# A change to a kernel

A Trainium2 kernel in raw Bass. Each change is traced through the code before it is run; then its result is given, and at the end why.

## The inputs

The reference program's inputs, by name, type and shape:

~~~text
dense_ctx: float32 [2048, 16]
ids: int32 [2048, 40]
tbl_0: float32 [125000, 64]
tbl_1: float32 [1000, 64]
tbl_2: float32 [12500, 64]
tbl_3: float32 [1000, 64]
tbl_4: float32 [125000, 64]
tbl_5: float32 [1250, 64]
tbl_6: float32 [125000, 64]
tbl_7: float32 [1250, 64]
tbl_8: float32 [1000, 64]
tbl_9: float32 [1000, 64]
tbl_10: float32 [1000, 64]
tbl_11: float32 [1000, 64]
tbl_12: float32 [1000, 64]
tbl_13: float32 [1000, 64]
tbl_14: float32 [1000, 64]
tbl_15: float32 [1250, 64]
tbl_16: float32 [1250, 64]
tbl_17: float32 [12500, 64]
tbl_18: float32 [1000, 64]
tbl_19: float32 [1000, 64]
tbl_20: float32 [1250, 64]
tbl_21: float32 [1000, 64]
tbl_22: float32 [1000, 64]
tbl_23: float32 [1250, 64]
tbl_24: float32 [12500, 64]
tbl_25: float32 [12500, 64]
tbl_26: float32 [12500, 64]
tbl_27: float32 [1250, 64]
tbl_28: float32 [1000, 64]
tbl_29: float32 [1000, 64]
tbl_30: float32 [12500, 64]
tbl_31: float32 [1250, 64]
tbl_32: float32 [12500, 64]
tbl_33: float32 [1250, 64]
tbl_34: float32 [1250, 64]
tbl_35: float32 [1250, 64]
tbl_36: float32 [1250, 64]
tbl_37: float32 [1250, 64]
tbl_38: float32 [1250, 64]
tbl_39: float32 [1250, 64]
W_top1: float32 [796, 512]
b_top1: float32 [512]
W_top2: float32 [512, 256]
b_top2: float32 [256]
W_top3: float32 [256, 1]
L0_rec_W: float32 [780, 64, 64]
~~~

## The kernel

This version passes the check below. Parts that the changes do not touch are left out, as marked.

~~~python
import concourse.bass as bass
from concourse import mybir
from contextlib import ExitStack
import itertools
BATCH, FIELDS, DIM = 2048, 40, 64
PAIRS = FIELDS * (FIELDS - 1) // 2
DENSE, H1, H2 = 16, 512, 256
P = 128
CB = 512
CHUNKS = BATCH // CB
SUB = CB // P
T = FIELDS // 2
FT = 4
FF = 2 * FT
ROW_REST = 4
ROW_RING = 3
REDUCE_LAG = 3
VECTOR_RING = 2
VECTOR_EVERY = 5
VECTOR_SPACE = 8
POOL_RING = 2
POOL_EVERY = 5
LEVELS = (32, 16, 8, 4, 2, 1)
TILE = 32
TILES = P // TILE
SUMB = 2
PRING = 6
LAG = 4
UBUF = 3
GRING = 4
SLOT = 4
WRING = 7
PIECE_RING = 3
HUB = FT
SWAP = T
EARLY = 9
EARLY_EVERY = 2
ZTWO = 2
EMB_RING = 14
TSTEPS = T // 2
M1, M2 = H1 // P, H2 // P
TOP_GROUPS = M1 + M2 + 1
TOP_EVERY = 6
TRANSPOSE_LEAD = 2
LANDING = 9
FIELD_STEPS = 4.2
FIRST_PART = 48
SECOND_CHUNK = 130
def pair(i, j):
    return i * FIELDS - i * (i + 1) // 2 + (j - i - 1)
def field(t, half):
    return 2 * HUB + 1 - half if t == SWAP else 2 * t + half
def make_columns():
# ... lines 54 to 68 left out
def banks_of(step):
    return (step[1], step[1] + 1) if step[0] == "half" else (HUB, HUB) if step[0] == "hub" else (step[2], step[2])
def moving(step, h, e):
    if step[0] == "half":
        return step[1] + h if h != e else step[2 + h]
    return step[1 + 2 * h + e] if step[0] == "hub" else step[1]
def fields_of(step, h, e):
    return field(moving(step, h, e), h), field(banks_of(step)[h], e)
RUNS = {0: (((6, 0, 5), (4, 5, 6), (6, 6, 8)), ((7, 0, 6), (5, 6, 8))),
        1: (((4, 0, 4), (2, 4, 5), (0, 5, 6), (2, 6, 8)), ((5, 0, 4), (3, 4, 6), (1, 6, 8)))}
AGAINST = {0: range(FF), 1: [f % FT for f in range(FF)]}
ROW_TILES = list(range(FT, T)) + [0, 1]
def runs_of(t):
    return RUNS[t] if t in RUNS else tuple(((2 * t + h, 0, FF),) for h in (0, 1))
def row_pairs(t):
    out, seen = [], set()
    for runs in runs_of(t):
        for at, first, last in runs:
            for f in AGAINST.get(t, range(FF))[first:last]:
                new = f != at and (at, f) not in seen and (f, at) not in seen and (t not in RUNS or f < at or f == at + 1)
                seen.add((at, f))
                out.append((at, f) if new else None)
    return out
def tiles_used(step):
    if step[0] == "two":
        return tiles_used(step[1]) + tiles_used(step[2])
    if step[0] == "row":
        return sorted({at // 2 for runs in runs_of(step[1]) for at, _, _ in runs})
    tiles = {*banks_of(step), *(moving(step, h, e) for h in (0, 1) for e in (0, 1))}
    return sorted({HUB if t == SWAP else t for t in tiles})
COLUMN_STEPS = make_columns()
ROW_STEPS = [("row", t, s) for t in [1, 0] + ROW_TILES[:-2] for s in range(SUB)]
N_COLUMNS = len(COLUMN_STEPS)
PARTS = 2
def make_whole():
    steps, rows = [], list(ROW_STEPS)
    every = (N_COLUMNS - ROW_REST) / len(rows)
    for m, step in enumerate(COLUMN_STEPS):
        while rows and m >= (len(ROW_STEPS) - len(rows)) * every:
            assert max(tiles_used(rows[0])) <= max(max(tiles_used(x)) for x in COLUMN_STEPS[:m + 1])
            steps.append(rows.pop(0))
        steps.append(step)
    assert not rows
    return steps
def make_first():
# ... lines 114 to 116 left out
        rows = [("row", x[1], q * SUB // PARTS + x[2] // PARTS) for x in ROW_STEPS if x[2] % PARTS == 0]
# ... lines 118 to 125 left out
    return steps
def spread(columns, rows):
    every = (len(columns) + 1) / (len(rows) + 1)
    out = []
    for m in range(len(columns) + 1):
        count = len(rows) if m == len(columns) else min(len(rows), int((m + 1) / every))
        out += rows[sum(x[0] == "row" for x in out):count]
        out += columns[m:m + 1]
    return out
WHOLE = make_whole()
FIRST = make_first()
N = len(WHOLE)
assert len(FIRST) == N
STEPS = [FIRST] + [WHOLE] * (CHUNKS - 1)
COLUMNS = [[n for n, s in enumerate(steps) if s[0] != "row"] for steps in STEPS]
ROWS = [[n for n, s in enumerate(steps) if s[0] == "row"] for steps in STEPS]
assert all(len(x) == N_COLUMNS // (PARTS if c == 0 else 1) * (PARTS if c == 0 else 1) for c, x in enumerate(COLUMNS))
GROUPS = 2
LAST_GROUP = GROUPS - 1
ROW_BLOCK = 2 * GROUPS
ROW_BLOCKS = -(-len(ROW_TILES) * 2 * FF // P)
ZG = ROW_BLOCK + ROW_BLOCKS
LAST_BLOCK = ZG - 1
DENSE_ROW = len(ROW_TILES) * 2 * FF - (ROW_BLOCKS - 1) * P
LASTK = DENSE_ROW + DENSE
assert LASTK <= P
H2_BLOCK = 2
def parts(c):
    return range(PARTS) if c == 0 else range(1)
def samples(c, q):
    width = CB // len(parts(c))
    return slice(q * width, (q + 1) * width)
def blocks_of(c, q):
    count = SUB // len(parts(c))
    return range(q * count, (q + 1) * count)
def part_of(c, n):
    return n * len(parts(c)) // N
def stream(c, q):
    return q if c == 0 else PARTS - 1 + c
STREAMS = stream(CHUNKS - 1, 0) + 1
WSLOTS = N_COLUMNS // SLOT
assert WSLOTS * SLOT == N_COLUMNS
def column_of(c, n):
    return len(parts(c)) * COLUMNS[c].index(n) % N_COLUMNS
def slot_of(c, n):
    return stream(c, part_of(c, n)) * WSLOTS + column_of(c, n) // SLOT
def make_pieces():
    out = []
    for c in range(CHUNKS):
        for n in ROWS[c]:
            x = stream(c, part_of(c, n)), STEPS[c][n][1]
            if x not in out:
                out.append(x)
    return out
PIECES = make_pieces()
PIECE = {x: i for i, x in enumerate(PIECES)}
def piece_of(c, n):
    return PIECE[stream(c, part_of(c, n)), STEPS[c][n][1]]
SLOT_DONE = {slot_of(c, n): c * N + n for c in range(CHUNKS) for n in COLUMNS[c]}
PIECE_DONE = {piece_of(c, n): c * N + n for c in range(CHUNKS) for n in ROWS[c]}
def make_loads():
    out = [(SLOT_DONE.get(x - WRING, -1), 2 * x / WRING, "slot", x) for x in range(STREAMS * WSLOTS)]
    out += [(PIECE_DONE.get(x - PIECE_RING, -1), 2 * x / PIECE_RING - 1, "piece", x) for x in range(len(PIECES))]
    return [x[2:] for x in sorted(out)]
LOADS = make_loads()
Z_FIRST = (0, P // 2)
assert Z_FIRST[1] % (SUMB * PARTS) == 0
def group_at(m):
    return max(g for g in range(GROUPS) if Z_FIRST[g] <= m)
def make_places():
    out, count = [], [0] * GROUPS
    for m, step in enumerate(COLUMN_STEPS):
        g = group_at(m)
        sums = []
        for halves in (((0, 0), (0, 1)), ((1, 0), (1, 1))):
            k = count[g]
            count[g] += 1
            sums += [(h, e, e, k % TILES, k // TILES) for h, e in halves]
        out.append(sums)
    assert max(count) <= P
    return out
PLACES = make_places()
Z_LAST = {}
for m, sums in enumerate(PLACES):
    for h, e, bank, cg, r in sums:
        Z_LAST[group_at(m), bank, cg] = m, h, e
def make_batches():
    out = []
    for c in range(CHUNKS):
        width = len(parts(c))
        batches = []
        for q in parts(c):
            for g in range(GROUPS):
                end = Z_FIRST[g + 1] if g < LAST_GROUP else N_COLUMNS
                for m in range(Z_FIRST[g], end, SUMB * width):
                    batches.append((q, g, range(m, min(m + SUMB * width, end))))
        out.append(batches)
    return out
BATCHES = make_batches()
SUMS_BEFORE = [sum(len(BATCHES[x]) for x in range(c)) for c in range(CHUNKS)]
def last_product(c, j):
    q, _, columns = BATCHES[c][j]
    return (q * N_COLUMNS + columns[-1]) // len(parts(c))
PRODUCT_SUMMED = {}
# ... lines 230 to 233 left out
Z_GROUPS = {}
for c in range(CHUNKS):
    for j, (q, g, _) in enumerate(BATCHES[c]):
        Z_GROUPS[c, g, q] = j
Z_ORDER = list(Z_GROUPS)
TOPS = [(1, m, ZG) for m in range(M1)] + [(2, m, M1) for m in range(M2)] + [(3, 0, M2)]
assert len(TOPS) == TOP_GROUPS
def make_needs():
    needs = {}
    for c in range(CHUNKS):
        for n, s in enumerate(STEPS[c]):
            for t in tiles_used(s):
                needs.setdefault((c, part_of(c, n), t // 2), n)
    return needs
NEEDS = make_needs()
def make_emb_last():
    out = {}
    for c in range(CHUNKS):
        for n, step in enumerate(STEPS[c]):
            for t in tiles_used(step):
                out[c, t // 2] = c * N + n
    return out
EMB_LAST = make_emb_last()
def emb_at(c, t):
    return (c * TSTEPS + t // 2) % EMB_RING * 2 + t % 2
def emb_before(c, i):
    x = c * TSTEPS + i - EMB_RING
    return EMB_LAST[divmod(x, TSTEPS)] if x >= 0 else None
def last_batch_step(c, j):
    return c * N + COLUMNS[c][last_product(c, j)] + LAG
def make_top_steps():
    out = []
    for c in range(1, CHUNKS):
        batches = [j for j in range(len(BATCHES[c])) if j % TOP_EVERY == 0]
        out += [last_batch_step(c, j) for j in batches[:TOP_GROUPS]]
    return out
TOP_STEPS = make_top_steps()
def make_reducers():
    rows = [c * N + n for c in range(CHUNKS) for n in ROWS[c]]
    early = [x for x in rows if x < N // PARTS and max(tiles_used(FIRST[x])) <= EARLY]
    on_vector = set(early[EARLY_EVERY - 1::EARLY_EVERY])
    on_vector.update([x for x in rows if x < N and x not in early][VECTOR_EVERY - 1::VECTOR_EVERY])
    for at in TOP_STEPS:
        on_vector.update([x for x in rows if x <= at and x // N == at // N][-VECTOR_RING:])
    others = [x for x in rows if x >= N and x not in on_vector]
    on_pool = set(others[POOL_EVERY - 1::POOL_EVERY])
    return [x for x in rows if x not in on_vector and x not in on_pool], sorted(on_vector), sorted(on_pool)
ON_SCALAR, ON_VECTOR, ON_POOL = make_reducers()
def reduced_in(c, which):
    return sum(x < (c + 1) * N for x in which)
def issue_step(c, q, f):
    if c == 0 and q == 0:
        return 0
    i, j = f // 4, f % 4
    here = NEEDS[c, q, i]
    before = NEEDS[c, q, i - 1] if i else here - 4
    in_time = c * N + before + j * (here - before) / 4 - 14
    steady = SECOND_CHUNK + FIELD_STEPS * ((c - 1) * FIELDS + f) if c else FIRST_PART + FIELD_STEPS / PARTS * f
    return max(1, int(min(in_time, steady)))
TRANSPOSES = [(c, i, q) for c in range(CHUNKS) for q in parts(c) for i in range(TSTEPS)]
TURN_OF = {x: n for n, x in enumerate(TRANSPOSES)}
# ... lines 295 to 308 left out
GATHERS, RING_USE, GATHERED = make_gathers()
RING_ORDER = list(RING_USE)
def make_order():
# ... lines 312 to 324 left out
    sums = [(c, j) for c in range(CHUNKS) for j in range(len(BATCHES[c]))]
    tops = []
    reduces, turns = [], []
    def add_sum():
        at, j = sums.pop(0)
        out.append(("sum", at, j))
        q, g, _ = BATCHES[at][j]
        if Z_GROUPS[at, g, q] == j:
            out.append(("copy z", at, g, q))
        return at, j
    for c in range(CHUNKS):
        for n in range(N):
# ... lines 337 to 344 left out
            while reduces and reduces[0][0] <= c * N + n:
                _, at, r = reduces.pop(0)
                out.append(("reduce", at, r))
                if c * N + n >= at * N + ROWS[at][-1] and not any(x[1] == at for x in reduces):
                    turns += [(c * N + n + LAG, at, x) for x in (0, 1)]
            while turns and turns[0][0] <= c * N + n:
                out.append(("turn",) + turns.pop(0)[1:])
            while sums and sums[0][0] * N + COLUMNS[sums[0][0]][last_product(*sums[0])] + LAG <= c * N + n:
                at, j = add_sum()
                if j == len(BATCHES[at]) - 1:
                    tops = [("top", at, group) for group in range(TOP_GROUPS)]
                elif tops and j % TOP_EVERY == 0:
                    out.append(tops.pop(0))
    out += [("reduce", at, r) for _, at, r in reduces]
    while sums:
# ... lines 360 to 365 left out
ORDER = make_order()
def make_pool_order():
    out = [(issue_step(c, q, 2 * t + e), "gather", c, q, t, e) for c, q, t in GATHERS for e in (0, 1)]
    for x in ON_POOL:
        place = max([i for i, o in enumerate(out) if o[0] <= x + 1], default=-1) + 1
        out.insert(place, (x + 1, "reduce", x))
    return [o[1:] for o in out]
POOL_ORDER = make_pool_order()
USES = [o for o in ORDER if o[0] in ("pairs", "transpose", "turn", "top")]
BUFFER = {o: i % UBUF for i, o in enumerate(USES)}
BEFORE = {o: USES[i - UBUF] if i >= UBUF else None for i, o in enumerate(USES)}
Z_COPIES = [o[1:] if o[0] == "copy z" else (o[1], ROW_BLOCK + 2 * o[2], 0) for o in ORDER if o[0] in ("copy z", "turn")]
Z_COPY = {x: i + 1 for i, x in enumerate(Z_COPIES)}
def pair_tower(nc, ids, tables, w_pairs, w_rows, dense, w1, b1, w2, b2, w3, y):
    f32 = mybir.dt.float32
    i32, u32 = mybir.dt.int32, mybir.dt.uint32
    ALU = mybir.AluOpType
    ACT = mybir.ActivationFunctionType
    ctx = ExitStack()
    with ctx:
        def sb(name, shape, dt=f32):
            return ctx.enter_context(nc.sbuf_tensor(name, shape, dt))
        def sem(name):
            return ctx.enter_context(nc.semaphore(name))
# ... lines 390 to 397 left out
        row_prod = sb("row_prod", [P, ROW_RING, 2, FF * DIM])
        row_prod_p = sb("row_prod_p", [P, POOL_RING, 2, FF * DIM])
        row_prod_v = sb("row_prod_v", [P, VECTOR_RING, 2, FF * DIM])
        row_sums = sb("row_sums", [P, 2, SUB, ROW_BLOCKS * P])
        z = sb("z", [P, ZG + ZTWO, CB])
        h1 = sb("h1", [P, M1, CB])
        h2 = z[:, H2_BLOCK:H2_BLOCK + M2, :]
        ysb = h1[0:1, 0, :]
        w12s = sb("w12s", [P, 2, ZG, P])
        w3s = sb("w3s", [P, M2])
        b1s = sb("b1s", [P, M1])
        b2s = sb("b2s", [P, M2])
        ident = sb("ident", [P, P])
        band = sb("band", [P, 2 * TILE - 1])
        u = ctx.enter_context(nc.psum_tensor("u", [P, UBUF, 2, CB], f32))
        zacc = ctx.enter_context(nc.psum_tensor("zacc", [P, 2, CB], f32))
        index_loaded = sem("index_loaded")
        rest_loaded = sem("rest_loaded")
        small_loaded = sem("small_loaded")
        w12_loaded = [sem(f"w12_loaded{i}") for i in (0, 1)]
        dense_loaded = sem("dense_loaded")
        ident_made = sem("ident_made")
        band_made = sem("band_made")
        sums_cleared = sem("sums_cleared")
# ... lines 422 to 435 left out
        z_copied = sem("z_copied")
        top_ready = sem("top_ready")
        top_copied = sem("top_copied")
        out_stored = sem("out_stored")
        block = ctx.enter_context(nc.Block())
        def z_blocks(c, q, count=1):
            first = q + (ZG * (c % 2) if q < ZTWO else 0)
            return z[:, first:first + count, :]
        @block.sync
        def _(sp):
            first = len(blocks_of(0, 0)) * FIELDS
            sp.dma_start(index[:, 0:first], ids[:, 0:first]).then_inc(index_loaded, 16)
            for i, (kind, x) in enumerate(LOADS):
                if i == WRING + PIECE_RING:
                    sp.dma_start(index[:, first:], ids[:, first:]).then_inc(rest_loaded, 16)
                if kind == "slot":
                    if x >= WRING:
                        sp.wait_ge(u_ready, SLOT_DONE[x - WRING] + 1)
                    sp.dma_start(weights[:, x % WRING, :, :], w_pairs[x % WSLOTS, :, :, :]).then_inc(w_loaded[x % WRING], 16)
                else:
                    if x >= PIECE_RING:
                        sp.wait_ge(u_ready, PIECE_DONE[x - PIECE_RING] + 1)
                    sp.dma_start(row_weights[:, x % PIECE_RING, :], w_rows[ROW_TILES.index(PIECES[x][1]), :, :]
                                 ).then_inc(piece_loaded[x % PIECE_RING], 16)
        @block.gpsimd
        def _(pool):
            pool.memset(ident[:, :], 0.0).then_inc(ident_made, 1)
            pool.wait_ge(ident_made, 1)
            pool.affine_select(out=ident[:, :], in_=ident[:, :], compare_op=ALU.not_equal, fill=1.0, base=0,
                               pattern=[[-1, P]], channel_multiplier=1).then_inc(ident_made, 1)
            pool.wait_ge(index_loaded, 16)
            def gather(c, q, t, e):
                if (c, q, t, e) == (0, 1, 0, 0):
                    pool.wait_ge(rest_loaded, 16)
                if e == 0 and t < FT:
                    if c >= 2 and t == 0:
                        pool.wait_ge(prod_ready, (c - 2) * N + ROWS[c - 2][-1] + 1)
                    if c >= 2:
                        pool.wait_ge(rows_transposed, TURN_OF[c - 2, t // 2, len(parts(c - 2)) - 1] + 1)
                elif e == 0 and RING_USE[c, q, t] >= GRING:
                    at, part, tile = RING_ORDER[RING_USE[c, q, t] - GRING]
                    pool.wait_ge(rows_transposed, TURN_OF[at, tile // 2, part] + 1)
                if issue_step(c, q, 2 * t + e):
                    pool.wait_ge(prod_ready, issue_step(c, q, 2 * t + e))
                for s in blocks_of(c, q):
                    col = (c * SUB + s) * FIELDS + 2 * t + e
                    if t < FT:
                        to = first_fields[:, c % 2, s, t * P + e * DIM:t * P + (e + 1) * DIM]
                        done = first_gathered[t]
                    else:
                        to = gathered[:, RING_USE[c, q, t] % GRING, s, e * DIM:(e + 1) * DIM]
                        done = rows_gathered[RING_USE[c, q, t] % GRING]
                    pool.indirect_dma_start(
                        out=to, out_offset=None, in_=tables[2 * t + e],
                        in_offset=bass.IndirectOffsetOnAxis(ap=index[:, col:col + 1].bitcast(u32), axis=0),
                    ).then_inc(done, 16)
            def reduce_row(at):
                c, n = divmod(at, N)
                r = ON_POOL.index(at)
                pool.wait_ge(prod_ready, at + 1)
                if c >= 2 and at == min(x for x in ON_POOL if x >= c * N):
                    pool.wait_ge(rows_turned, 2 * (c - 1))
                _, t, s = STEPS[c][n]
                q = 2 * ROW_TILES.index(t) * FF
                x = row_prod_p[:, r % POOL_RING, :, :].rearrange("p h (f d) -> p (h f) d", d=DIM)
                for i, width in enumerate(LEVELS):
                    if i:
                        pool.wait_ge(halved, r * (len(LEVELS) - 1) + i)
                    last = i == len(LEVELS) - 1
                    to = row_sums[:, c % 2, s, q:q + 2 * FF].unsqueeze(2) if last else x[:, :, 0:width]
                    nc.gpsimd.tensor_tensor(to, x[:, :, 0:width], x[:, :, width:2 * width], ALU.add
                                            ).then_inc(rows_reduced_p if last else halved, 1)
            for o in POOL_ORDER:
                if o[0] == "gather":
                    gather(*o[1:])
                else:
                    reduce_row(o[1])
        @block.scalar
        def _(act):
            act.dma_start(w3s[:, :], w3).then_inc(small_loaded, 16)
            act.dma_start(b1s[:, :], b1).then_inc(small_loaded, 16)
            act.dma_start(b2s[:, :], b2).then_inc(small_loaded, 16)
            def load_w12(b):
                if b % (M1 + M2) < M1:
                    act.dma_start(w12s[:, b % 2, :, :], w1[:, b % (M1 + M2), :, :]).then_inc(w12_loaded[b % 2], 16)
                else:
                    act.dma_start(w12s[:, b % 2, 0:M1, :], w2[:, b % (M1 + M2) - M1, :, :]
                                  ).then_inc(w12_loaded[b % 2], 16)
            load_w12(0)
            load_w12(1)
            def copy_emb(c, i, q, o):
                act.wait_ge(rows_transposed, TURN_OF[c, i, q] + 1)
                if emb_before(c, i) is not None:
                    act.wait_ge(prod_ready, emb_before(c, i) + 1)
                at = samples(c, q)
                if i == HUB // 2:
                    if c >= 2:
                        act.wait_ge(prod_ready, (c - 1) * N)
                    for h in (0, 1):
                        to, of = slice((1 - h) * DIM, (2 - h) * DIM), slice(h * DIM, (h + 1) * DIM)
                        nc.scalar.activation(emb_swap[to, c % 2, at], u[of, BUFFER[o], HUB % 2, at], ACT.Copy)
                first = emb_at(c, 2 * i)
                nc.scalar.activation(emb[:, first:first + 2, at], u[:, BUFFER[o], :, at], ACT.Copy).then_inc(emb_ready, 1)
            def copy_z(c, g, q):
                act.wait_ge(sums_done, SUMS_BEFORE[c] + Z_GROUPS[c, g, q] + 1)
                free_z(c, 2 * g)
                at = samples(c, q)
                nc.scalar.activation(z_blocks(c, 2 * g, 2)[:, :, at], zacc[:, :, at], ACT.Copy).then_inc(z_copied, 1)
                if g == LAST_GROUP and q == len(parts(c)) - 1:
                    act.dma_start(z[DENSE_ROW:LASTK, LAST_BLOCK, :], dense[:, c * CB:(c + 1) * CB]
                                  ).then_inc(dense_loaded, 16)
            def free_z(c, q):
                if c and q >= ZTWO:
                    act.wait_ge(top_ready, (c - 1) * TOP_GROUPS +
                                (TOP_GROUPS if H2_BLOCK <= q < H2_BLOCK + M2 else M1))
            def copy_turned(c, x, o):
                act.wait_ge(rows_turned, 2 * c + x + 1)
                first = ROW_BLOCK + 2 * x
                free_z(c, first)
                if x == 0:
                    ins = nc.scalar.activation(z[:, first:first + 2, :], u[:, BUFFER[o], :, :], ACT.Copy)
                else:
                    ins = nc.scalar.activation(z[0:DENSE_ROW, first, :], u[0:DENSE_ROW, BUFFER[o], 0, :], ACT.Copy)
                ins.then_inc(z_copied, 1)
            def reduce_rows(c, n):
                act.wait_ge(prod_ready, c * N + n + 1)
                r = ON_SCALAR.index(c * N + n)
                if c >= 2 and c * N + n == min(x for x in ON_SCALAR if x >= c * N):
                    act.wait_ge(rows_turned, 2 * (c - 1))
                _, t, s = STEPS[c][n]
                slot = r % ROW_RING
                for h in (0, 1):
                    for f in range(FF):
                        q = (2 * ROW_TILES.index(t) + h) * FF + f
                        x = row_prod[:, slot, h, f * DIM:(f + 1) * DIM]
                        last = nc.scalar.activation(x, x, ACT.Copy, accum_out=row_sums[:, c % 2, s, q:q + 1])
                last.then_inc(rows_reduced, 1)
            def copy_top(c, group, o):
                layer, m, _ = TOPS[group]
                acc = u[:, BUFFER[o], 0, :]
                act.wait_ge(top_ready, c * TOP_GROUPS + group + 1)
                if layer == 1:
                    if m == 0:
                        act.wait_ge(small_loaded, 3 * 16)
                        if c:
                            act.wait_ge(out_stored, c * 16)
                    ins = nc.scalar.activation(h1[:, m, :], acc, ACT.Relu, bias=b1s[:, m:m + 1])
                elif layer == 2:
                    ins = nc.scalar.activation(h2[:, m, :], acc, ACT.Relu, bias=b2s[:, m:m + 1])
                else:
                    ins = nc.scalar.activation(ysb, acc[0:1, :], ACT.Copy)
                ins.then_inc(top_copied, 1)
                if group < M1 + M2 and c * (M1 + M2) + group + 2 < CHUNKS * (M1 + M2):
                    load_w12(c * (M1 + M2) + group + 2)
                if layer == 3:
                    act.wait_ge(top_copied, (c + 1) * TOP_GROUPS)
                    act.dma_start(y[:, c * CB:(c + 1) * CB], ysb).then_inc(out_stored, 16)
            for o in ORDER:
                if o[0] == "transpose":
                    copy_emb(o[1], o[2], o[3], o)
# ... lines 596 to 601 left out
                elif o[0] == "top":
                    copy_top(o[1], o[2], o)
            act.wait_ge(out_stored, CHUNKS * 16)
        @block.vector
        def _(dve):
            dve.memset(band[:, :], 0.0).then_inc(band_made, 1)
            dve.wait_ge(band_made, 1)
            dve.memset(band[:, TILE - 1:TILE], 1.0).then_inc(band_made, 1)
            dve.memset(row_sums[:, :, :, ROW_BLOCKS * P - P + DENSE_ROW:], 0.0).then_inc(sums_cleared, 1)
            def multiply(c, n, o):
                step = STEPS[c][n]
                products = u[:, BUFFER[o], :, :]
                q = part_of(c, n)
                dve.wait_ge(u_ready, c * N + n + 1)
                if step[0] == "row":
                    _, t, s = step
# ... lines 618 to 622 left out
                    if c * N + n in ON_VECTOR:
                        r = ON_VECTOR.index(c * N + n)
                        result = row_prod_v[:, r % VECTOR_RING, :, :]
                        if r >= VECTOR_RING:
                            dve.wait_ge(rows_reduced_v, r - VECTOR_RING + 1)
                    elif c * N + n in ON_POOL:
                        r = ON_POOL.index(c * N + n)
                        result = row_prod_p[:, r % POOL_RING, :, :]
                        if r >= POOL_RING:
                            dve.wait_ge(rows_reduced_p, r - POOL_RING + 1)
                    else:
                        r = ON_SCALAR.index(c * N + n)
                        result = row_prod[:, r % ROW_RING, :, :]
                        if r >= ROW_RING:
                            dve.wait_ge(rows_reduced, r - ROW_RING + 1)
                    if n == min(x for x in ROWS[c] if part_of(c, x) == q):
                        for t in range(FT):
                            dve.wait_ge(first_gathered[t], GATHERED[c, q, t] * 16)
                    if len(x.shape) == len(products.shape) and x.shape[1] == 4:
                        result = result.rearrange("p h (i s) -> p (h i) s", i=2)
# ... lines 643 to 645 left out
                if c or m >= PRING:
                    dve.wait_ge(sums_done, PRODUCT_SUMMED[c * N_COLUMNS + m - PRING])
                dve.wait_ge(emb_ready, TURN_OF[c, max(tiles_used(step)) // 2, q] + 1)
                result = prod[:, (c * N_COLUMNS + m) % PRING, :, :]
                if step[0] == "two":
# ... lines 651 to 672 left out
            def reduce_row(c, n):
                dve.wait_ge(prod_ready, c * N + n + 1)
                if c >= 2 and c * N + n == min(x for x in ON_VECTOR if x >= c * N):
                    dve.wait_ge(rows_turned, 2 * (c - 1))
                _, t, s = STEPS[c][n]
                q = 2 * ROW_TILES.index(t) * FF
                x = row_prod_v[:, ON_VECTOR.index(c * N + n) % VECTOR_RING, :, :].rearrange("p h (f d) -> p (h f) d", d=DIM)
                nc.vector.tensor_reduce(row_sums[:, c % 2, s, q:q + 2 * FF], x,
                                        mybir.AxisListType.X, ALU.add).then_inc(rows_reduced_v, 1)
# ... lines 682 to 687 left out
        def _(pe):
            def buffer_free(o):
                last = BEFORE[o]
                if last is None:
                    return
                if last[0] == "pairs":
                    pe.wait_ge(prod_ready, last[1] * N + last[2] + 1)
                elif last[0] == "transpose":
                    pe.wait_ge(emb_ready, TURN_OF[last[1:]] + 1)
                elif last[0] == "turn":
                    pe.wait_ge(z_copied, Z_COPY[last[1], ROW_BLOCK + 2 * last[2], 0])
                else:
                    pe.wait_ge(top_copied, last[1] * TOP_GROUPS + last[2] + 1)
            def transpose_step(c, i, q, b):
                for h in (0, 1):
                    t = 2 * i + h
                    if t < FT:
                        pe.wait_ge(first_gathered[t], GATHERED[c, q, t] * 16)
                    else:
                        ring = RING_USE[c, q, t] % GRING
                        pe.wait_ge(rows_gathered[ring], GATHERED[c, q, t] * 16)
                    for s in blocks_of(c, q):
                        x = first_fields[:, c % 2, s, t * P:(t + 1) * P] if t < FT else gathered[:, ring, s, :]
                        last = nc.tensor.transpose(u[:, b, h, s * P:(s + 1) * P], x, ident[:, :])
                last.then_inc(rows_transposed, 1)
# ... lines 713 to 752 left out
            def sum_step(c, j):
                q, g, columns = BATCHES[c][j]
                pe.wait_ge(prod_ready, c * N + COLUMNS[c][last_product(c, j)] + 1)
                before = Z_ORDER.index((c, g, q)) - 1
                if before >= 0 and (j == 0 or BATCHES[c][j - 1][:2] != (q, g)):
                    pe.wait_ge(z_copied, Z_COPY[Z_ORDER[before]])
                for m in columns:
                    x, i = divmod(q * N_COLUMNS + m, len(parts(c)))
# ... lines 761 to 767 left out
            def turn_rows(c, x, b):
                pe.wait_ge(rows_reduced, reduced_in(c, ON_SCALAR))
                pe.wait_ge(rows_reduced_v, reduced_in(c, ON_VECTOR))
                if c:
                    pe.wait_ge(rows_reduced_p, reduced_in(c, ON_POOL))
                for g in range(2) if x == 0 else range(1):
                    first = (2 * x + g) * P
                    for s in range(SUB):
                        last = nc.tensor.transpose(u[:, b, g, s * P:(s + 1) * P], row_sums[:, c % 2, s, first:first + P],
                                                   ident[:, :])
                last.then_inc(rows_turned, 1)
            def top_group(c, group, b):
                layer, m, count = TOPS[group]
                acc = u[:, b, 0, :]
                if layer == 2 and m == 0:
                    pe.wait_ge(top_copied, c * TOP_GROUPS + M1)
                elif layer == 3:
                    pe.wait_ge(small_loaded, 3 * 16)
                    pe.wait_ge(top_copied, c * TOP_GROUPS + M1 + M2)
                if layer < 3:
                    x = c * (M1 + M2) + group
                    pe.wait_ge(w12_loaded[x % 2], (x // 2 + 1) * 16)
                for q in range(count):
                    if layer == 1:
                        if m == 0:
                            pe.wait_ge(z_copied, Z_COPY[(c, ROW_BLOCK + (q - ROW_BLOCK) // 2 * 2, 0) if q >= ROW_BLOCK
                                                        else (c, q // 2, len(parts(c)) - 1)])
                            if q == LAST_BLOCK:
                                pe.wait_ge(dense_loaded, (c + 1) * 16)
                        rows = LASTK if q == LAST_BLOCK else P
                        last = nc.tensor.matmul(acc, w12s[0:rows, m % 2, q, :], z_blocks(c, q)[0:rows, 0, :],
                                                start=(q == 0), stop=(q == count - 1))
                    elif layer == 2:
                        last = nc.tensor.matmul(acc, w12s[:, (M1 + m) % 2, q, :], h1[:, q, :],
                                                start=(q == 0), stop=(q == count - 1))
                    else:
                        last = nc.tensor.matmul(acc[0:1, :], w3s[:, q:q + 1], h2[:, q, :],
                                                start=(q == 0), stop=(q == count - 1))
                last.then_inc(top_ready, 1)
            pe.wait_ge(ident_made, 2)
            pe.wait_ge(band_made, 2)
            pe.wait_ge(sums_cleared, 1)
            for o in ORDER:
                if o[0] in ("pairs", "transpose", "turn", "top"):
# ... lines 812 to 822 left out
def z_rows():
    out = []
    for m, s in enumerate(COLUMN_STEPS):
        for h, e, bank, cg, r in PLACES[m]:
            row = (2 * group_at(m) + bank) * P + TILE * cg + r
            out.append((row, pair(*sorted(fields_of(s, h, e)))))
    for r, t in enumerate(ROW_TILES):
        out += [(ROW_BLOCK * P + r * 2 * FF + i, pair(*sorted(x))) for i, x in enumerate(row_pairs(t)) if x]
    assert sorted(p for _, p in out) == list(range(PAIRS))
    return out
def kernel(**inputs):
# ... lines 834 to 838 left out
    def given(name, a):
        a = np.ascontiguousarray(a)
        arrays[name] = a
        return nc.dram_tensor(name, a.shape, mybir.dt.from_np(a.dtype), kind="ExternalInput").ap()
    ids = np.asarray(inputs["ids"])
    ids = given("ids", ids.reshape(CHUNKS * SUB, P, FIELDS).transpose(1, 0, 2).reshape(P, -1))
    tables = [given(f"tbl_{f}", np.asarray(inputs[f"tbl_{f}"])) for f in range(FIELDS)]
    w = np.asarray(inputs["L0_rec_W"])
    def matrix(at, other):
        return w[pair(at, other)] if at < other else w[pair(other, at)].T
    w_pairs = np.zeros((2, DIM, N_COLUMNS, P), w.dtype)
# ... lines 850 to 852 left out
    w_pairs = given("w_pairs", w_pairs.reshape(P, WSLOTS, SLOT, P).transpose(1, 0, 2, 3))
    w_rows = np.zeros((len(ROW_TILES), 2, DIM, FF, DIM), w.dtype)
# ... lines 855 to 858 left out
    w_rows = given("w_rows", w_rows.reshape(len(ROW_TILES), P, FF * DIM))
    top1 = np.asarray(inputs["W_top1"])
    w1 = np.zeros((ZG * P, H1), top1.dtype)
    for row, p in z_rows():
        w1[row] = top1[p]
    w1[LAST_BLOCK * P + DENSE_ROW:LAST_BLOCK * P + LASTK] = top1[PAIRS:]
    w1 = given("w_top1", w1.reshape(ZG, P, M1, P).transpose(1, 2, 0, 3))
    w2 = given("w_top2", np.asarray(inputs["W_top2"]).reshape(M1, P, M2, P).transpose(1, 2, 0, 3))
    w3 = given("w_top3", np.asarray(inputs["W_top3"]).reshape(M2, P).T)
    b1 = given("b_top1", np.asarray(inputs["b_top1"]).reshape(M1, P).T)
    b2 = given("b_top2", np.asarray(inputs["b_top2"]).reshape(M2, P).T)
    dense = given("dense", np.asarray(inputs["dense_ctx"]).T)
    y = nc.dram_tensor("y", (BATCH, 1), mybir.dt.float32, kind="ExternalOutput").ap()
    pair_tower(nc, ids, tables, w_pairs, w_rows, dense, w1, b1, w2, b2, w3, y.rearrange("b o -> o b"))
    r = run_bass_kernel_spmd(nc, [arrays], core_ids=[0])
    return r.results[0]["y"]
~~~

## The check

Each version is built for the chip and then run in the instruction-level simulator with its race detector on. The run must end, and the outputs must be finite and agree with the reference within bounds. A version can fail by a data race, a semaphore race, a deadlock, NaN or inf, wrong values, a read of memory that it has not written, or a refusal by the build. The simulator fills memory that was never written with NaN and refuses most reads of bytes that still belong to an earlier tile. The race detector takes semaphore waits and drains, with what follows from them, as order. Queue order serves between TensorE's matmuls and transposes, except in the row-tile case below; on another engine it does not order a compute instruction's write after an earlier compute instruction's read, whatever the distance. It also counts as data races, when nothing orders them, two engines on one PSUM bank and 32-partition quadrant, reads included; two matmuls from different row tiles of one tiling mode into one bank and quadrant; and two Pool instructions in which different Q7 cores both read or both write the same 16 partitions, the cores being counted from each operand's start partition. A wait on an engine's compute instruction covers its earlier compute instructions. Most reads of SBUF or PSUM bytes last written under another tensor's name are refused, padding included.

## Change 1, to the kernel above

~~~diff
--- before.py
+++ after.py
@@ -19,7 +19,7 @@
 VECTOR_EVERY = 5
 VECTOR_SPACE = 8
 POOL_RING = 2
-POOL_EVERY = 5
+POOL_EVERY = 4
 LEVELS = (32, 16, 8, 4, 2, 1)
 TILE = 32
 TILES = P // TILE
@@ -36,16 +36,19 @@
 EARLY = 9
 EARLY_EVERY = 2
 ZTWO = 2
-EMB_RING = 14
+EMB_RING = 12
 TSTEPS = T // 2
 M1, M2 = H1 // P, H2 // P
-TOP_GROUPS = M1 + M2 + 1
-TOP_EVERY = 6
+TOP_GROUPS = M1 // 2 + M2 // 2 + 1
+TOP_EVERY = 12
+TOP_FIRST = 5
+TURN_LAG = 12
 TRANSPOSE_LEAD = 2
-LANDING = 9
-FIELD_STEPS = 4.2
-FIRST_PART = 48
-SECOND_CHUNK = 130
+LANDING = 14
+FIRST_PART = 40
+FIRST_STEPS = 2
+CHUNK_STEPS = {1: (115, 3.9), 2: (280, 4.9), 3: (480, 4.9)}
+POOL_FROM = 275
 def pair(i, j):
     return i * FIELDS - i * (i + 1) // 2 + (j - i - 1)
 def field(t, half):
@@ -148,8 +151,10 @@
 LAST_BLOCK = ZG - 1
 DENSE_ROW = len(ROW_TILES) * 2 * FF - (ROW_BLOCKS - 1) * P
 LASTK = DENSE_ROW + DENSE
-assert LASTK <= P
+assert LASTK <= DIM
 H2_BLOCK = 2
+FULL_ROWS = (ROW_BLOCKS - 1) * P
+DENSE_AT = FULL_ROWS + DENSE_ROW
 def parts(c):
     return range(PARTS) if c == 0 else range(1)
 def samples(c, q):
@@ -236,8 +241,10 @@
     for j, (q, g, _) in enumerate(BATCHES[c]):
         Z_GROUPS[c, g, q] = j
 Z_ORDER = list(Z_GROUPS)
-TOPS = [(1, m, ZG) for m in range(M1)] + [(2, m, M1) for m in range(M2)] + [(3, 0, M2)]
+TOPS = [(1, 0), (1, 2), (2, 0), (3, 0)]
 assert len(TOPS) == TOP_GROUPS
+FULL = ZG - 1
+W12_BLOCKS = 2 * FULL + 1
 def make_needs():
     needs = {}
     for c in range(CHUNKS):
@@ -264,7 +271,7 @@
 def make_top_steps():
     out = []
     for c in range(1, CHUNKS):
-        batches = [j for j in range(len(BATCHES[c])) if j % TOP_EVERY == 0]
+        batches = range(TOP_FIRST, len(BATCHES[c]), TOP_EVERY)
         out += [last_batch_step(c, j) for j in batches[:TOP_GROUPS]]
     return out
 TOP_STEPS = make_top_steps()
@@ -275,7 +282,7 @@
     on_vector.update([x for x in rows if x < N and x not in early][VECTOR_EVERY - 1::VECTOR_EVERY])
     for at in TOP_STEPS:
         on_vector.update([x for x in rows if x <= at and x // N == at // N][-VECTOR_RING:])
-    others = [x for x in rows if x >= N and x not in on_vector]
+    others = [x for x in rows if x >= POOL_FROM and x not in on_vector]
     on_pool = set(others[POOL_EVERY - 1::POOL_EVERY])
     return [x for x in rows if x not in on_vector and x not in on_pool], sorted(on_vector), sorted(on_pool)
 ON_SCALAR, ON_VECTOR, ON_POOL = make_reducers()
@@ -288,7 +295,8 @@
     here = NEEDS[c, q, i]
     before = NEEDS[c, q, i - 1] if i else here - 4
     in_time = c * N + before + j * (here - before) / 4 - 14
-    steady = SECOND_CHUNK + FIELD_STEPS * ((c - 1) * FIELDS + f) if c else FIRST_PART + FIELD_STEPS / PARTS * f
+    begin, every = CHUNK_STEPS[c] if c else (FIRST_PART, FIRST_STEPS)
+    steady = begin + every * f
     return max(1, int(min(in_time, steady)))
 TRANSPOSES = [(c, i, q) for c in range(CHUNKS) for q in parts(c) for i in range(TSTEPS)]
 TURN_OF = {x: n for n, x in enumerate(TRANSPOSES)}
@@ -346,14 +354,14 @@
                 _, at, r = reduces.pop(0)
                 out.append(("reduce", at, r))
                 if c * N + n >= at * N + ROWS[at][-1] and not any(x[1] == at for x in reduces):
-                    turns += [(c * N + n + LAG, at, x) for x in (0, 1)]
+                    turns += [(c * N + n + TURN_LAG, at, x) for x in (0, 1)]
             while turns and turns[0][0] <= c * N + n:
                 out.append(("turn",) + turns.pop(0)[1:])
             while sums and sums[0][0] * N + COLUMNS[sums[0][0]][last_product(*sums[0])] + LAG <= c * N + n:
                 at, j = add_sum()
                 if j == len(BATCHES[at]) - 1:
                     tops = [("top", at, group) for group in range(TOP_GROUPS)]
-                elif tops and j % TOP_EVERY == 0:
+                elif tops and j >= TOP_FIRST and (j - TOP_FIRST) % TOP_EVERY == 0:
                     out.append(tops.pop(0))
     out += [("reduce", at, r) for _, at, r in reduces]
     while sums:
@@ -398,13 +406,13 @@
         row_prod = sb("row_prod", [P, ROW_RING, 2, FF * DIM])
         row_prod_p = sb("row_prod_p", [P, POOL_RING, 2, FF * DIM])
         row_prod_v = sb("row_prod_v", [P, VECTOR_RING, 2, FF * DIM])
-        row_sums = sb("row_sums", [P, 2, SUB, ROW_BLOCKS * P])
+        row_sums = sb("row_sums", [P, 2, SUB, FULL_ROWS + DIM])
         z = sb("z", [P, ZG + ZTWO, CB])
         h1 = sb("h1", [P, M1, CB])
         h2 = z[:, H2_BLOCK:H2_BLOCK + M2, :]
-        ysb = h1[0:1, 0, :]
-        w12s = sb("w12s", [P, 2, ZG, P])
-        w3s = sb("w3s", [P, M2])
+        ysb = h1[:, 0, 0:P]
+        w12s = sb("w12s", [P, 2, W12_BLOCKS, P])
+        w3s = sb("w3s", [P, M2, TILE])
         b1s = sb("b1s", [P, M1])
         b2s = sb("b2s", [P, M2])
         ident = sb("ident", [P, P])
@@ -415,7 +423,7 @@
         rest_loaded = sem("rest_loaded")
         small_loaded = sem("small_loaded")
         w12_loaded = [sem(f"w12_loaded{i}") for i in (0, 1)]
-        dense_loaded = sem("dense_loaded")
+        dense_loaded = [sem(f"dense_loaded{i}") for i in (0, 1)]
         ident_made = sem("ident_made")
         band_made = sem("band_made")
         sums_cleared = sem("sums_cleared")
@@ -512,17 +520,21 @@
                     reduce_row(o[1])
         @block.scalar
         def _(act):
-            act.dma_start(w3s[:, :], w3).then_inc(small_loaded, 16)
+            act.dma_start(w3s[:, :, :], w3).then_inc(small_loaded, 16)
             act.dma_start(b1s[:, :], b1).then_inc(small_loaded, 16)
             act.dma_start(b2s[:, :], b2).then_inc(small_loaded, 16)
-            def load_w12(b):
-                if b % (M1 + M2) < M1:
-                    act.dma_start(w12s[:, b % 2, :, :], w1[:, b % (M1 + M2), :, :]).then_inc(w12_loaded[b % 2], 16)
+            def load_dense(c):
+                act.dma_start(row_sums[:, c % 2, :, DENSE_AT:DENSE_AT + DENSE], dense[:, c * SUB:(c + 1) * SUB, :]
+                              ).then_inc(dense_loaded[c % 2], 16)
+            def load_w12(x):
+                if x % (TOP_GROUPS - 1) < M1 // 2:
+                    act.dma_start(w12s[:, x % 2, :, :], w1[x % (TOP_GROUPS - 1), :, :, :]).then_inc(w12_loaded[x % 2], 16)
                 else:
-                    act.dma_start(w12s[:, b % 2, 0:M1, :], w2[:, b % (M1 + M2) - M1, :, :]
-                                  ).then_inc(w12_loaded[b % 2], 16)
+                    act.dma_start(w12s[:, x % 2, 0:M2 * M1, :], w2).then_inc(w12_loaded[x % 2], 16)
             load_w12(0)
             load_w12(1)
+            load_dense(0)
+            load_dense(1)
             def copy_emb(c, i, q, o):
                 act.wait_ge(rows_transposed, TURN_OF[c, i, q] + 1)
                 if emb_before(c, i) is not None:
@@ -541,13 +553,10 @@
                 free_z(c, 2 * g)
                 at = samples(c, q)
                 nc.scalar.activation(z_blocks(c, 2 * g, 2)[:, :, at], zacc[:, :, at], ACT.Copy).then_inc(z_copied, 1)
-                if g == LAST_GROUP and q == len(parts(c)) - 1:
-                    act.dma_start(z[DENSE_ROW:LASTK, LAST_BLOCK, :], dense[:, c * CB:(c + 1) * CB]
-                                  ).then_inc(dense_loaded, 16)
             def free_z(c, q):
                 if c and q >= ZTWO:
                     act.wait_ge(top_ready, (c - 1) * TOP_GROUPS +
-                                (TOP_GROUPS if H2_BLOCK <= q < H2_BLOCK + M2 else M1))
+                                (TOP_GROUPS if H2_BLOCK <= q < H2_BLOCK + M2 else M1 // 2))
             def copy_turned(c, x, o):
                 act.wait_ge(rows_turned, 2 * c + x + 1)
                 first = ROW_BLOCK + 2 * x
@@ -555,8 +564,11 @@
                 if x == 0:
                     ins = nc.scalar.activation(z[:, first:first + 2, :], u[:, BUFFER[o], :, :], ACT.Copy)
                 else:
-                    ins = nc.scalar.activation(z[0:DENSE_ROW, first, :], u[0:DENSE_ROW, BUFFER[o], 0, :], ACT.Copy)
+                    for h in (0, 1):
+                        ins = nc.scalar.activation(z[h * DIM:(h + 1) * DIM, first, :], u[0:DIM, BUFFER[o], 0, :], ACT.Copy)
                 ins.then_inc(z_copied, 1)
+                if x == 1 and c + 2 < CHUNKS:
+                    load_dense(c + 2)
             def reduce_rows(c, n):
                 act.wait_ge(prod_ready, c * N + n + 1)
                 r = ON_SCALAR.index(c * N + n)
@@ -571,25 +583,27 @@
                         last = nc.scalar.activation(x, x, ACT.Copy, accum_out=row_sums[:, c % 2, s, q:q + 1])
                 last.then_inc(rows_reduced, 1)
             def copy_top(c, group, o):
-                layer, m, _ = TOPS[group]
-                acc = u[:, BUFFER[o], 0, :]
+                layer, first = TOPS[group]
+                acc = u[:, BUFFER[o], :, :]
                 act.wait_ge(top_ready, c * TOP_GROUPS + group + 1)
-                if layer == 1:
-                    if m == 0:
-                        act.wait_ge(small_loaded, 3 * 16)
-                        if c:
-                            act.wait_ge(out_stored, c * 16)
-                    ins = nc.scalar.activation(h1[:, m, :], acc, ACT.Relu, bias=b1s[:, m:m + 1])
-                elif layer == 2:
-                    ins = nc.scalar.activation(h2[:, m, :], acc, ACT.Relu, bias=b2s[:, m:m + 1])
+                if group == 0:
+                    act.wait_ge(small_loaded, 3 * 16)
+                    if c:
+                        act.wait_ge(out_stored, c * 16)
+                if layer < 3:
+                    for m in (0, 1):
+                        to, bias = (h1, b1s) if layer == 1 else (h2, b2s)
+                        ins = nc.scalar.activation(to[:, first + m, :], acc[:, m, :], ACT.Relu,
+                                                   bias=bias[:, first + m:first + m + 1])
                 else:
-                    ins = nc.scalar.activation(ysb, acc[0:1, :], ACT.Copy)
+                    ins = nc.scalar.activation(ysb, acc[:, 0, 0:P], ACT.Copy)
                 ins.then_inc(top_copied, 1)
-                if group < M1 + M2 and c * (M1 + M2) + group + 2 < CHUNKS * (M1 + M2):
-                    load_w12(c * (M1 + M2) + group + 2)
+                next_load = c * (TOP_GROUPS - 1) + group + 2
+                if layer < 3 and next_load < CHUNKS * (TOP_GROUPS - 1):
+                    load_w12(next_load)
                 if layer == 3:
                     act.wait_ge(top_copied, (c + 1) * TOP_GROUPS)
-                    act.dma_start(y[:, c * CB:(c + 1) * CB], ysb).then_inc(out_stored, 16)
+                    act.dma_start(y[c, :, :], ysb[0:P:TILE, :]).then_inc(out_stored, 16)
             for o in ORDER:
                 if o[0] == "transpose":
                     copy_emb(o[1], o[2], o[3], o)
@@ -607,7 +621,7 @@
             dve.memset(band[:, :], 0.0).then_inc(band_made, 1)
             dve.wait_ge(band_made, 1)
             dve.memset(band[:, TILE - 1:TILE], 1.0).then_inc(band_made, 1)
-            dve.memset(row_sums[:, :, :, ROW_BLOCKS * P - P + DENSE_ROW:], 0.0).then_inc(sums_cleared, 1)
+            dve.memset(row_sums[:, :, :, DENSE_AT + DENSE:FULL_ROWS + DIM], 0.0).then_inc(sums_cleared, 1)
             def multiply(c, n, o):
                 step = STEPS[c][n]
                 products = u[:, BUFFER[o], :, :]
@@ -768,41 +782,47 @@
             def turn_rows(c, x, b):
                 pe.wait_ge(rows_reduced, reduced_in(c, ON_SCALAR))
                 pe.wait_ge(rows_reduced_v, reduced_in(c, ON_VECTOR))
-                if c:
+                if reduced_in(c, ON_POOL):
                     pe.wait_ge(rows_reduced_p, reduced_in(c, ON_POOL))
-                for g in range(2) if x == 0 else range(1):
+                if x == 1:
+                    pe.wait_ge(dense_loaded[c % 2], (c // 2 + 1) * 16)
+                for g in range(2 - x):
                     first = (2 * x + g) * P
                     for s in range(SUB):
-                        last = nc.tensor.transpose(u[:, b, g, s * P:(s + 1) * P], row_sums[:, c % 2, s, first:first + P],
-                                                   ident[:, :])
+                        sums = row_sums[:, c % 2, s, first:first + (P if x == 0 else DIM)]
+                        rows = P if x == 0 else DIM
+                        last = nc.tensor.transpose(u[0:rows, b, g, s * P:(s + 1) * P], sums, ident[:, :])
                 last.then_inc(rows_turned, 1)
             def top_group(c, group, b):
-                layer, m, count = TOPS[group]
-                acc = u[:, b, 0, :]
-                if layer == 2 and m == 0:
-                    pe.wait_ge(top_copied, c * TOP_GROUPS + M1)
-                elif layer == 3:
+                layer, first = TOPS[group]
+                x = c * (TOP_GROUPS - 1) + group
+                if layer < 3:
+                    pe.wait_ge(w12_loaded[x % 2], (x // 2 + 1) * 16)
+                if layer == 1:
+                    for m in (0, 1):
+                        for q in range(FULL):
+                            if first + m == 0:
+                                pe.wait_ge(z_copied, Z_COPY[(c, ROW_BLOCK, 0) if q >= ROW_BLOCK else
+                                                            (c, q // 2, len(parts(c)) - 1)])
+                            nc.tensor.matmul(u[:, b, m, :], w12s[:, x % 2, m * FULL + q, :], z_blocks(c, q)[:, 0, :],
+                                             start=(q == 0), stop=False)
+                    if first == 0:
+                        pe.wait_ge(z_copied, Z_COPY[c, ROW_BLOCK + 2, 0])
+                    for m in (0, 1):
+                        half = slice(m * DIM, (m + 1) * DIM)
+                        last = nc.tensor.matmul(u[:, b, m, :], w12s[half, x % 2, 2 * FULL, :], z_blocks(c, FULL)[half, 0, :],
+                                                start=False, stop=True)
+                elif layer == 2:
+                    pe.wait_ge(top_copied, c * TOP_GROUPS + group)
+                    for m, q in itertools.product((0, 1), range(M1)):
+                        last = nc.tensor.matmul(u[:, b, m, :], w12s[:, x % 2, m * M1 + q, :], h1[:, q, :],
+                                                start=(q == 0), stop=(q == M1 - 1))
+                else:
                     pe.wait_ge(small_loaded, 3 * 16)
-                    pe.wait_ge(top_copied, c * TOP_GROUPS + M1 + M2)
-                if layer < 3:
-                    x = c * (M1 + M2) + group
-                    pe.wait_ge(w12_loaded[x % 2], (x // 2 + 1) * 16)
-                for q in range(count):
-                    if layer == 1:
-                        if m == 0:
-                            pe.wait_ge(z_copied, Z_COPY[(c, ROW_BLOCK + (q - ROW_BLOCK) // 2 * 2, 0) if q >= ROW_BLOCK
-                                                        else (c, q // 2, len(parts(c)) - 1)])
-                            if q == LAST_BLOCK:
-                                pe.wait_ge(dense_loaded, (c + 1) * 16)
-                        rows = LASTK if q == LAST_BLOCK else P
-                        last = nc.tensor.matmul(acc, w12s[0:rows, m % 2, q, :], z_blocks(c, q)[0:rows, 0, :],
-                                                start=(q == 0), stop=(q == count - 1))
-                    elif layer == 2:
-                        last = nc.tensor.matmul(acc, w12s[:, (M1 + m) % 2, q, :], h1[:, q, :],
-                                                start=(q == 0), stop=(q == count - 1))
-                    else:
-                        last = nc.tensor.matmul(acc[0:1, :], w3s[:, q:q + 1], h2[:, q, :],
-                                                start=(q == 0), stop=(q == count - 1))
+                    pe.wait_ge(top_copied, c * TOP_GROUPS + group)
+                    for q, g in itertools.product(range(M2), range(SUB)):
+                        last = nc.tensor.matmul(u[g * TILE:(g + 1) * TILE, b, 0, 0:P], w3s[:, q, :],
+                                                h2[:, q, g * P:(g + 1) * P], start=(q == 0), stop=(q == M2 - 1))
                 last.then_inc(top_ready, 1)
             pe.wait_ge(ident_made, 2)
             pe.wait_ge(band_made, 2)
@@ -862,13 +882,22 @@
     for row, p in z_rows():
         w1[row] = top1[p]
     w1[LAST_BLOCK * P + DENSE_ROW:LAST_BLOCK * P + LASTK] = top1[PAIRS:]
-    w1 = given("w_top1", w1.reshape(ZG, P, M1, P).transpose(1, 2, 0, 3))
-    w2 = given("w_top2", np.asarray(inputs["W_top2"]).reshape(M1, P, M2, P).transpose(1, 2, 0, 3))
-    w3 = given("w_top3", np.asarray(inputs["W_top3"]).reshape(M2, P).T)
+    w1 = w1.reshape(ZG, P, M1 // 2, 2, P)
+    pieces = np.zeros((M1 // 2, P, W12_BLOCKS, P), top1.dtype)
+    pieces[:, :, :2 * FULL] = w1[:FULL].transpose(2, 1, 3, 0, 4).reshape(M1 // 2, P, 2 * FULL, P)
+    for m in (0, 1):
+        pieces[:, m * DIM:(m + 1) * DIM, 2 * FULL] = w1[FULL, :DIM, :, m].transpose(1, 0, 2)
+    w1 = given("w_top1", pieces)
+    w2 = np.asarray(inputs["W_top2"]).reshape(M1, P, M2, P).transpose(1, 2, 0, 3)
+    w2 = given("w_top2", w2.reshape(P, M2 * M1, P))
+    w3 = np.zeros((P, M2, TILE), top1.dtype)
+    w3[:, :, 0] = np.asarray(inputs["W_top3"]).reshape(M2, P).T
+    w3 = given("w_top3", w3)
     b1 = given("b_top1", np.asarray(inputs["b_top1"]).reshape(M1, P).T)
     b2 = given("b_top2", np.asarray(inputs["b_top2"]).reshape(M2, P).T)
-    dense = given("dense", np.asarray(inputs["dense_ctx"]).T)
+    dense = np.asarray(inputs["dense_ctx"]).reshape(CHUNKS * SUB, P, DENSE).transpose(1, 0, 2)
+    dense = given("dense", dense)
     y = nc.dram_tensor("y", (BATCH, 1), mybir.dt.float32, kind="ExternalOutput").ap()
-    pair_tower(nc, ids, tables, w_pairs, w_rows, dense, w1, b1, w2, b2, w3, y.rearrange("b o -> o b"))
+    pair_tower(nc, ids, tables, w_pairs, w_rows, dense, w1, b1, w2, b2, w3, y.rearrange("(c s p) o -> c s (p o)", s=SUB, p=P))
     r = run_bass_kernel_spmd(nc, [arrays], core_ids=[0])
     return r.results[0]["y"]
~~~

### Trace

1. The hunks in order.
 - Constants: `POOL_EVERY` 4, `EMB_RING` 12, `TOP_GROUPS` 2+1+1=4, `TOP_EVERY` 12, `TOP_FIRST` 5, `TURN_LAG` 12, `LANDING` 14, and a new gather timetable.
 - `FULL_ROWS`, `DENSE_AT`, a tighter `LASTK` assert, a new `TOPS`, and `W12_BLOCKS`.
 - Top step positions, `POOL_FROM`, `issue_step`, and turn and top placement.
 - SBUF shapes of `row_sums`, `w12s`, `w3s`, with `ysb` now a [128,128] view; `dense_loaded` becomes a pair.
 - Scalar queue: `load_dense`, `load_w12`, `copy_z` without its DMA, `free_z`, `copy_turned`, `copy_top`, the `y` store.
 - Vector: the `row_sums` memset range.
 - PE: `turn_rows` and `top_group`.
 - Host: layouts of w1, w2, w3, dense and y.

2. Constants. `ROW_TILES` has 18 entries, so there are 288 row sums; `ROW_BLOCKS`=3, `ZG`=7, `FULL`=6, `DENSE_ROW`=32, `LASTK`=48, which meets `assert LASTK <= DIM`. `FULL_ROWS`=256 and `DENSE_AT`=288. There are 72 row steps. Rows cover 16·16+28=284 pairs, leaving 496, which is 124 columns of four, so N=196.

3. Space: `w12s` goes from 2·7·128·4=7168 to 2·13·512=13312 bytes, `w3s` gains 248, and `row_sums` loses 2·4·64·4=2048. The growth is about 4.3 KB before `emb`. Its declaration is left out, but `emb_at` now indexes four tiles fewer. The total cannot be formed.

4. Is every `row_sums` byte written before the turn reads it? Row reductions fill columns 0 to 287, `load_dense` fills 288:304, and the memset fills 304:320. Together they cover the width of 320 for both buffers. PE waits `sums_cleared`, the three reducer counts and `dense_loaded[c % 2]`. For c=0 and 1 the dense value is 16, for c=2 and 3 it is 32.

5. Can `load_dense(c+2)` overtake the turn? It is issued in `copy_turned` for x=1, after `act.wait_ge(rows_turned, 2 * c + x + 1)`, so all reads of that buffer are finished. PE also passed the previous dense wait before that, so no increment from load c+2 can serve load c's wait. Pair semaphores keep the two loads in flight apart, as the Trainium skill's DMA page asks.

6. Last block operands. The transpose takes [128,64] into `u[0:64, b, 0, ...]`. Two activations copy PSUM partitions 0:64 to z partitions 0:64 and 64:128 of block 6; the shift of 64 has the form `emb_swap` uses. The increment sits on the second, and a wait on it covers the first. Rows 48 to 63 hold zeros against zero weights, so no NaN arises.

7. Row tiles in layer 1. For m=0 the six full matmuls go to bank 0 of the buffer, then K=64 from partitions 0:64; for m=1 the six go to bank 1, then K=64 from partitions 64:128. Do different row tiles of one mode meet in one bank? No: the two half matmuls have separate banks, and the full ones are another mode. Each bank has exactly one `start=(q == 0)`. The skill's TensorE page says matmuls complete in program order, so the increment on `last` covers the m=0 half too.

8. Weight layout. `pieces[:, :, :12]` is indexed [group, partition, m·6+q], matching `m * FULL + q`. Block 12 holds `w1[6, :64, group, m]` on partitions m·64 onward, matching `w12s[half, x % 2, 2 * FULL, :]`. w2 reshapes to m·4+q, matching `m * M1 + q`. Values agree.

9. Weight ring. x = 3c+group. Loads 0 and 1 go out first. After copying group 0 of chunk 0, load 2 goes to slot 0, whose reader x=0 ended by `top_ready`≥1. x=3 waits `w12_loaded[1]`≥32, the second load of slot 1. The last load is x=11, as `next_load < 12` requires. No slot is overwritten early.

10. Layer 2 waits `top_copied` ≥ 4c+2 and layer 3 waits 4c+3, the counts after groups 1 and 2. `h2` overlays z blocks 2 and 3; its writer waits `top_ready` 4c+3, after layer 1. `free_z` waits 4(c-1)+4 for blocks 2 and 3, and 4(c-1)+2 for the others: exactly the last readers.

11. Layer 3 writes `u[g * TILE:(g + 1) * TILE, b, 0, 0:P]` with M=32 and K=128. Does interleaving q outside g break accumulation? Each g owns one quadrant, and the skill's PSUM page says groups in different quadrants of one bank are independent. All 128 partitions are written before the [128,128] copy.

12. Output. `ysb` overlays h1 block 0; layer 2's reads are over by `top_ready` 4c+4. The next chunk's group 0 waits `out_stored` c·16 before rewriting h1. The DMA reads partitions 0, 32, 64, 96 through dim 0 against `y[c]` of shape [4,128]. The element order s·128+p is the batch order.

13. Turn against top. In a whole chunk the last row is at 190, so its turns come near 190+lag+12, about step 10 of the next chunk when the lag is near `REDUCE_LAG`. The first top is at j=5, column 11, step 18, plus 4 is 22. For chunk 0 the last row is at most 195, which still leaves about nine steps for the lag. Exact reduce placement is in the omitted part of make_order. Tops fall at j=5, 17, 29, 41 of 62 batches, before the copy of z group 1 at j=61, so `free_z` is met.

14. Could the Pool queue deadlock behind a gather? Chunk 1 gathers end by 115+3.9·39=267, below `POOL_FROM`=275. Chunk 2 spans 280 to 471 and chunk 3 480 to 671, so order is monotone there. `if reduced_in(c, ON_POOL)` skips only zero counts.

15. Does `EMB_RING` 12 starve the transposes? i=2 and i=3 of a chunk reuse slots i=0 and i=1 of the one before. Columns cover fields 8 to 39, and tiles 0 to 3 serve only the early row steps of t=1 and 0, so those slots free early. i=4 waits for tiles 4 and 5 of the previous chunk. The gather needing i=4 transposed is field 24: 205, 397 and 597 against chunk starts 196, 392, 588. Field 16 of chunk 2 is at 358; field 11 at 333 plus 14 is 347. The timetable is consistent, though the transpose placement itself is left out.

16. Overwrites of emb wait `prod_ready` of `EMB_LAST`, computed with the new ring, so a short ring can stall but not race. Vector rows in later chunks are pairs before each top, now spaced wider, so its ring of two is less loaded.

17. No fault was found. The riskiest new access is the dense DMA into `row_sums`, closed by `pe.wait_ge(dense_loaded[c % 2], (c // 2 + 1) * 16)` and the `rows_turned` wait. The residual risk is a deadlock from unseen placement lines. The forecast is a pass.

Verdict before the run: it passes the check (chance of passing: 82 in 100).

### Result

The version passed the check.

## Why change 1 passed

A near version failed with a semaphore race:

~~~text
SemaphoreRace: PE (I-14407) waits for semaphore $105 dense_loaded >= 16, which can be met by Activation (I-3210) (incremented it to 16) and also by Activation (I-3211) (incremented it to 32): on hardware the wait may pass after either.
~~~

From that version to this one:

~~~diff
--- before.py
+++ after.py
@@ -424,5 +424,5 @@
         small_loaded = sem("small_loaded")
         w12_loaded = [sem(f"w12_loaded{i}") for i in (0, 1)]
-        dense_loaded = sem("dense_loaded")
+        dense_loaded = [sem(f"dense_loaded{i}") for i in (0, 1)]
         ident_made = sem("ident_made")
         band_made = sem("band_made")
@@ -526,5 +526,5 @@
             def load_dense(c):
                 act.dma_start(row_sums[:, c % 2, :, DENSE_AT:DENSE_AT + DENSE], dense[:, c * SUB:(c + 1) * SUB, :]
-                              ).then_inc(dense_loaded, 16)
+                              ).then_inc(dense_loaded[c % 2], 16)
             def load_w12(x):
                 if x % (TOP_GROUPS - 1) < M1 // 2:
@@ -786,5 +786,5 @@
                     pe.wait_ge(rows_reduced_p, reduced_in(c, ON_POOL))
                 if x == 1:
-                    pe.wait_ge(dense_loaded, (c + 1) * 16)
+                    pe.wait_ge(dense_loaded[c % 2], (c // 2 + 1) * 16)
                 for g in range(2 - x):
                     first = (2 * x + g) * P
~~~

The fragile place is the dense input. The two lines `load_dense(0)` and `load_dense(1)` start two DMAs with no wait between them, into the two halves of `row_sums`, and the turn of chunk 0 must know that its own half has landed.

In the near version both incremented one `dense_loaded`, and PE waited `(c + 1) * 16`. The message says that PE (I-14407) waits for 16, which I-3210 or I-3211 can meet; these are likely the two opening loads. The rule is in the message: a wait that different increments can meet is a race, when the increment it did not count is ordered neither after the wait nor after the increments it counted. The Trainium skill's DMA page gives the chip's reason: a DMA's 16 increments come from engines that finish independently, so two DMAs in flight on one semaphore can fill the count together before the first has landed.

The passing lines are `.then_inc(dense_loaded[c % 2], 16)` and `pe.wait_ge(dense_loaded[c % 2], (c // 2 + 1) * 16)`. Chunks 0 and 2 use one semaphore at 16 and 32, chunks 1 and 3 the other. The second load on each is issued only after `act.wait_ge(rows_turned, 2 * c + x + 1)`, which follows PE's wait for the first. So each value has one source. The chip was not run.

The trace in hindsight. The forecast was right. Step 5 decided it, for the real reason.

Three slips change nothing. Step 10's "the others" are blocks 4 to 6 only: `if c and q >= ZTWO:` gives blocks 0 and 1 no wait, and `z_blocks` alternates those between two places by chunk. Step 13's "about nine steps for the lag" is 11: the first top is at 196 + 22 = 218, and 218 - 195 - 12 = 11. Step 4's "the three reducer counts" is two for chunk 0, because `if reduced_in(c, ON_POOL):` skips the Pool wait there; step 14 has this right.

Step 13's lag, step 14's "order is monotone" and step 15's schedule rested on left-out lines: make_order, make_gathers and make_columns, the last two fixing gather order and the `in_time` bound. The pass settles, for the build and simulator, those deadlock doubts and the space total that step 3 could not form.

To carry over. When a DMA load is moved ahead so that two are in flight, check that each has its own semaphore, unless every wait counts both, and that the next load on that semaphore is issued only after the earlier wait has passed or after the earlier load's increments are known to be in.
